# Splitting the adjacency-to-bias conversion between the Pool and Vector engines for the last two slots of each row pair

A Trainium2 kernel in raw Bass, reviewed for correctness before it was run.

## The reference

~~~python
import numpy as np
import jax
import jax.numpy as jnp
def _softmax(x, axis=-1):
    return jax.nn.softmax(x, axis=axis)
def _gelu(x):
    return jax.nn.gelu(x, approximate=True)
def _silu(x):
    return jax.nn.silu(x)
def _sigmoid(x):
    return jax.nn.sigmoid(x)
def _layernorm(x, axis=-1, eps=1e-05):
    m = jnp.mean(x, axis=axis, keepdims=True)
    v = jnp.var(x, axis=axis, keepdims=True)
    return (x - m) / jnp.sqrt(v + eps)
def _scatter_add(tgt, idx, src, axis=0):
    return tgt.at[idx].add(src)
def _segment_sum(src, seg, n):
    return jax.ops.segment_sum(src, seg, n)
kernel_name = 'mk_adj_preln_d1_adj_r2_a637f5'
def setup_inputs(seed: int=0):
    np.random.seed(seed)
    _w = jnp.asarray
    def _rec_inputs():
        import jax
        import jax.numpy as jnp
        _gk = jax.random.key(seed)
        x = -0.0005207 + 1.001 * jax.random.normal(jax.random.fold_in(_gk, 1), (4096, 256), jnp.float32)
        _a = jax.random.bernoulli(jax.random.fold_in(_gk, 2), 0.00390625, (4096, 4096))
        _af = _a.astype(jnp.float32)
        adj = _af
        return (x, adj)
    x, adj = _rec_inputs()
    def _L0_gnn_setup():
        import jax, jax.numpy as jnp
        import numpy as np
        N = 2048
        INPUT_DIM = 256
        KEY_DIM = 64
        OUT_DIM = 256
        N_HEADS = 8
        IDENTITY_BIAS = 0.01
        MASK_VAL = 1e+16
        def _xavier(key, shape, gain=np.sqrt(2.0)):
            std = gain * np.sqrt(2.0 / (shape[-2] + shape[-1]))
            return jax.random.normal(key, shape, dtype=jnp.float32) * np.float32(std)
        key = jax.random.key(seed)
        kx, ka, kk, kq, kv, ko = jax.random.split(key, 6)
        node_matrix = jax.random.normal(kx, (N, INPUT_DIM), dtype=jnp.float32)
        adjacency_matrix = jax.random.bernoulli(ka, 0.01, (N, N)).astype(jnp.float32)
        Wks = _xavier(kk, (N_HEADS, INPUT_DIM, KEY_DIM))
        Wqs = _xavier(kq, (N_HEADS, INPUT_DIM, KEY_DIM))
        Wvs = _xavier(kv, (N_HEADS, INPUT_DIM, KEY_DIM))
        Wo = _xavier(ko, (N_HEADS, KEY_DIM, OUT_DIM))
        return {'node_matrix': node_matrix, 'adjacency_matrix': adjacency_matrix, 'Wks': Wks, 'Wqs': Wqs, 'Wvs': Wvs, 'Wo': Wo}
    _L0_gnn_all = _L0_gnn_setup()
    _L0_gnn_in = {k: v for k, v in _L0_gnn_all.items() if k in ('Wks', 'Wqs', 'Wvs', 'Wo')}
    del _L0_gnn_all
    return {'x': x, 'adj': adj, 'L0_gnn_Wks': _L0_gnn_in['Wks'], 'L0_gnn_Wqs': _L0_gnn_in['Wqs'], 'L0_gnn_Wvs': _L0_gnn_in['Wvs'], 'L0_gnn_Wo': _L0_gnn_in['Wo']}
def reference(x, adj, L0_gnn_Wks, L0_gnn_Wqs, L0_gnn_Wvs, L0_gnn_Wo):
    import jax
    import jax.numpy as jnp
    def _L0_gnn_ref(node_matrix, adjacency_matrix, Wks, Wqs, Wvs, Wo):
        import jax, jax.numpy as jnp
        import numpy as np
        N = 2048
        INPUT_DIM = 256
        KEY_DIM = 64
        OUT_DIM = 256
        N_HEADS = 8
        IDENTITY_BIAS = 0.01
        MASK_VAL = 1e+16
        def _xavier(key, shape, gain=np.sqrt(2.0)):
            std = gain * np.sqrt(2.0 / (shape[-2] + shape[-1]))
            return jax.random.normal(key, shape, dtype=jnp.float32) * np.float32(std)
        n = node_matrix.shape[0]
        kd = Wks.shape[-1]
        eye = jnp.eye(n, dtype=node_matrix.dtype)
        adj = jnp.maximum(adjacency_matrix, eye)
        q = jnp.einsum('nd,hdk->hnk', node_matrix, Wqs)
        k = jnp.einsum('nd,hdk->hnk', node_matrix, Wks)
        v = jnp.einsum('nd,hdk->hnk', node_matrix, Wvs)
        scores = jnp.einsum('hqk,hmk->hqm', q, k) * kd ** (-0.5)
        scores = scores + IDENTITY_BIAS * eye - MASK_VAL * (1.0 - adj)
        att = jax.nn.softmax(scores, axis=-1)
        return jnp.einsum('hqm,hmk,hko->qo', att, v, Wo)
    h = jnp.maximum(_layernorm(x, axis=-1), 0.0)
    x = x + _L0_gnn_ref(h, adj, L0_gnn_Wks, L0_gnn_Wqs, L0_gnn_Wvs, L0_gnn_Wo)
    return x
_drawn_inputs = setup_inputs
def setup_inputs(seed=0):
    import zlib
    import numpy as np
    out = dict(_drawn_inputs(seed))
    spreads = {}
    factors = {}
    for name, (base, spread) in spreads.items():
        noise = np.random.default_rng([zlib.crc32(name.encode()), seed]).standard_normal(out[name].shape)
        drawn = base * np.exp(spread * noise) if base else spread * noise
        out[name] = jnp.asarray(drawn.astype(out[name].dtype))
    for name, factor in factors.items():
        out[name] = (out[name] * factor).astype(out[name].dtype)
    return out
~~~

## The kernel before

This version passed the check below.

~~~python
from contextlib import ExitStack
import concourse.bass as bass
from concourse import mybir
from concourse.alu_op_type import AluOpType as ALU
ACT = mybir.ActivationFunctionType
AX_X = mybir.AxisListType.X
F32 = mybir.dt.float32
F32R = mybir.dt.float32r
BF16 = mybir.dt.bfloat16
N, D, HEADS, KD = 4096, 256, 8, 64
P = 128
DC = D // P
GROUP = 4
GROUPS = HEADS // GROUP
QT = 2
QW = QT * P
PAIRS = N // QW
STEPS = PAIRS * GROUP
MT = N // P
SLOT = 1024
SPT = N // SLOT
SLOTS = QT * SPT
LATE = 16
LC = N - LATE * P
TS = (MT - LATE) // 2
QUAD = P // 32
HALVES = 2
SP_MOVES = [[((j - d) % QUAD, j) for j in range(2 * half, 2 * half + 2) for d in (1, 3)] for half in range(HALVES)]
POOL_MOVES = [[((j - d) % QUAD, j) for j in range(2 * half, 2 * half + 2) for d in (0, 2)] for half in range(HALVES)]
MOVED = 16 * len(SP_MOVES[0])
OWN_EVERY = SLOT // QW
RING = 4
BANK = 512
CH = 512
CR = CH // P
NC = N // CH
EPS = 1e-5
SCALE = float(KD) ** -0.5
IDENTITY_BIAS = 0.01
MASK_VAL = 1e16
LOWEST = -3.0e38
PIECES = [(LC, N), (0, SLOT), (SLOT, LC)]
NE = len(PIECES)
START = 1
PT_START = 2
def count(i, h, per, extra):
    return i * (GROUP * per) + (h * per + extra)
def staged_in(j):
    return divmod(j - SPT, HALVES)
def ring_used(s):
    if s >= RING:
        return s - RING + 1 + RING
    return [b for b in range(TS) if b % RING == s][-1] + 1 - TS + RING
def wait_apart(engine, sem, value, passed):
    engine.wait_ge(sem, value)
    engine.sem_inc(passed, 1)
def group_programs(nc, sem, g, before, x, hT, adj, bias, Wk, Wq, Wv, Wo, base, result, t):
    (K2, V, S, B, PT, QH, QL, hq, wq, wo, O, Oodd, RB, acc, res, ident, notI, diag, mx, negm, sums, den, rden,
     stats, mv, rstd, half, xb, hc, wk, wv, psS, psT, psO, psP, rden_scratch, ones_set, consts) = t
    norm = g == 0
    heads = slice(g * GROUP, (g + 1) * GROUP)
    x_v = x.rearrange("(n r p) d -> n p r d", p=P, r=CR)
    psK = [[psS[pair][:, b * BANK:(b + 1) * BANK] for b in range(2)] for pair in range(GROUP // 2)]
    psV = [psO, psP]
    x_in = [sem(f"x_in{g}{b}") for b in range(2)]
    h_in = [sem(f"h_in{g}{b}") for b in range(2)]
    h_out = [sem(f"h_out{g}{b}") for b in range(2)]
    (w_in, wqo_in, half_set, stat1, aggr, var_ready, rstd_ready, normed, x_transposed, h_ready, k_proj, v_proj, k_hi, k_lo,
     v_act, v_dve) = (sem(f"{s}{g}") for s in (
         "w_in", "wqo_in", "half_set", "stat1", "aggr", "var_ready", "rstd_ready", "normed", "x_transposed", "h_ready",
         "k_proj", "v_proj", "k_hi", "k_lo", "v_act", "v_dve"))
    hq_in, base_in, stored = sem(f"hq_in{g}"), sem(f"base_in{g}"), sem(f"stored{g}")
    dve_passed, pool_passed = sem(f"dve_passed{g}"), sem(f"pool_passed{g}")
    late_moved = [[sem(f"late_moved{g}{q}{half}") for half in range(HALVES)] for q in range(QT)]
    late_sent = [[sem(f"late_sent{g}{q}{half}") for half in range(HALVES)] for q in range(QT)]
    adj_in = [[sem(f"adj_in{g}{q}{k}") for k in range(SPT)] for q in range(QT)]
    bias_kept = sem(f"bias_kept{g}")
    res_free = sem(f"res_free{g}")
    (bias_conv, bias_ready, q_proj, q_hi, q_lo, scores_ready, slot_masked, row_ready, probs_ready,
     transposed, pt_act, pt_free, o_ready, projected, summed, den_ready, head_added,
     late_transposed, late_used, odd_copied, o_summed, rden_stored, rden_in) = (
        sem(f"{s}{g}") for s in (
            "bias_conv", "bias_ready", "q_proj", "q_hi", "q_lo", "scores_ready", "slot_masked", "row_ready",
            "probs_ready", "transposed", "pt_act", "pt_free", "o_ready", "projected", "summed", "den_ready",
            "head_added", "late_transposed", "late_used", "odd_copied", "o_summed",
            "rden_stored", "rden_in"))
    def chunks(engine, body):
        with engine.Fori(0, NC // 2 - 1) as i:
            for b in range(2):
                body(i, b, True, True)
        body(NC // 2 - 1, 0, True, False)
        body(NC // 2 - 1, 1, False, False)
    def after(i, b):
        return (i, 1) if b == 0 else (i + 1, 0)
    def query_psum(first):
        return psT[0] if first else psP
    def wait_taken(engine, i, h, s):
        engine.wait_ge(pt_act, count(i, h, TS, s + 1 + PT_START))
    def T1(h):
        return S[:, (h + 1) % 2, 1, N - QT * LATE * P:N].rearrange("p (q n) -> p q n", q=QT)
    def last_step(i, h):
        return (i, h - 1) if h else (i - 1, GROUP - 1)
    def late_blocks(h, q, qi, qj):
        part = LATE * 32
        return (T1(h)[qi * 32:(qi + 1) * 32, q, qj * part:(qj + 1) * part],
                S[qj * 32:(qj + 1) * 32, h % 2, q, LC + qi * part:LC + (qi + 1) * part])
    def steps(engine, body):
        for h in range(GROUP):
            body(0, h, True, True, h > 0)
        with engine.Fori(1, PAIRS - 1) as i:
            for h in range(GROUP):
                body(i, h, True, True, True)
        for h in range(GROUP):
            body(PAIRS - 1, h, h + 1 < GROUP, h + 2 < GROUP, True)
    if not norm:
        late_used_before, late_moved_before, late_sent_before, slot_masked_before, projected_before, o_summed_before, head_added_before, bias_kept_before = before
    def sync_program(sp):
        def load_hq(i):
            sp.dma_start(hq[:, :, :], hT[:, :, bass.ds(i * QW, QW)]).then_inc(hq_in, 16)
        def load_x(i, b):
            sp.dma_start(xb[b], x_v[bass.ds(i * 2 + b, 1), :, :, :].rearrange("a p r d -> p (a r) d")).then_inc(x_in[b], 16)
        def load_h(i, b):
            sp.dma_start(hc[b], hT[:, :, bass.ds((i * 2 + b) * CH, CH)]).then_inc(h_in[b], 16)
        def load_bias(i, q, k):
            rows = bias[bass.ds(i * QW + q * P, P), k * SLOT:(k + 1) * SLOT]
            sp.dma_start(B[:, q, k * SLOT:(k + 1) * SLOT], rows).then_inc(adj_in[q][k], 16)
        def next_bias(i, q, k):
            sp.wait_ge(slot_masked, count(i, 0, SLOTS, q * SPT + k + 1 - SLOTS))
            load_bias(i, q, k)
        def keep_bias(i):
            sp.wait_ge(bias_ready, i * SLOTS + SLOTS)
            for q in range(QT):
                sp.dma_start(bias[bass.ds(i * QW + q * P, P), :], B[:, q, :]).then_inc(bias_kept, 16)
        load = load_x if norm else load_h
        if not norm:
            sp.wait_ge(late_used_before, STEPS - 1)
        load(0, 0)
        if not norm:
            for q in range(QT):
                for half in range(HALVES):
                    sp.wait_ge(late_moved_before[q][half], MOVED * STEPS)
                    sp.wait_ge(late_sent_before[q][half], MOVED * STEPS)
        for w, dst in ((Wk, wk), (Wv, wv)):
            for c in range(DC):
                sp.dma_start(dst[:, c, :].rearrange("p (h k) -> p h k", k=KD),
                             w[heads, c * P:(c + 1) * P, :].rearrange("h p k -> p h k")).then_inc(w_in, 16)
        load(0, 1)
        if not norm:
            sp.wait_ge(projected_before, STEPS + START)
        for c in range(DC):
            sp.dma_start(wq[:, c, :].rearrange("p (h k) -> p h k", k=KD),
                         Wq[heads, c * P:(c + 1) * P, :].rearrange("h p k -> p h k")).then_inc(wqo_in, 16)
        Wo_v = Wo[heads, :, :].rearrange("(a e) k d -> e k a d", e=2)
        for e in range(2):
            sp.dma_start(wo[e * KD:(e + 1) * KD, :, :], Wo_v[e]).then_inc(wqo_in, 16)
        if not norm:
            sp.wait_ge(bias_kept_before, 16 * QT * PAIRS)
            for q in range(QT):
                for k in range(SPT):
                    sp.wait_ge(slot_masked_before, SLOTS * STEPS + q * SPT + k + 1 - SLOTS)
                    load_bias(0, q, k)
        with sp.Fori(0, NC // 2 - 1) as i:
            for b in range(2):
                if norm:
                    sp.wait_ge(x_transposed, i * 2 + b + 1)
                else:
                    sp.wait_ge(v_proj, i * 4 + (2 * b + 2 + START))
                load(i + 1, b)
        if norm:
            sp.wait_ge(h_out[0], 16 * (1 + START))
        load_hq(0)
        if norm:
            for b in range(2):
                sp.wait_ge(h_out[b], 16 * (NC // 2 + START))
        sp.sem_inc(rden_stored, 16 * START)
        def move_late(i, h, q):
            sp.wait_ge(late_transposed, count(i, h, QT, q + 1))
            for half in range(HALVES):
                for qi, qj in SP_MOVES[half]:
                    src, dst = late_blocks(h, q, qi, qj)
                    sp.dma_start(dst, src).then_inc(late_moved[q][half], 16)
        def step(i, h, nxt, nxt2, prev):
            more = not (isinstance(i, int) and i == PAIRS - 1)
            bias_step = more and not norm and h == GROUP - 2
            move_late(i, h, 0)
            if bias_step:
                for k in range(2):
                    next_bias(i + 1, 0, k)
            move_late(i, h, 1)
            if bias_step:
                for k in range(2, SPT):
                    next_bias(i + 1, 0, k)
                for k in range(2):
                    next_bias(i + 1, 1, k)
            sp.wait_ge(den_ready, count(i, h, 1, 1))
            sp.dma_start(rden_scratch[h % 2], rden[:, :]).then_inc(rden_stored, 16)
            sp.wait_ge(rden_stored, count(i, h, 16, 16 + 16 * START))
            sp.wait_ge(o_ready, count(i, h, 1, START))
            sp.dma_start(RB[:, :], rden_scratch[h % 2].rearrange("p q -> (p q)").partition_broadcast(KD)).then_inc(rden_in, 16)
            if bias_step:
                for k in range(2, SPT):
                    next_bias(i + 1, 1, k)
            if norm and h == 0:
                keep_bias(i)
            if h == 1 and more:
                sp.wait_ge(q_proj, count(i, 4, 1, 0))
                load_hq(i + 1)
        steps(sp, step)
    def gpsimd_program(pool):
        def load_adj(i, q, k, first=False):
            if not first:
                if q == 0 and k == 0:
                    wait_apart(pool, bias_kept, i * (16 * QT), pool_passed)
                pool.wait_ge(slot_masked, count(i, 0, SLOTS, q * SPT + k + 1 - SLOTS))
            rows = adj[bass.ds(i * QW + q * P, P), k * SLOT:(k + 1) * SLOT]
            pool.dma_start(B[:, q, k * SLOT:(k + 1) * SLOT], rows).then_inc(adj_in[q][k], 16)
        def convert(i, q, k, own_slot):
            wait_apart(pool, adj_in[q][k], i * 16 + 16, pool_passed)
            part = B[:, q, k * SLOT:(k + 1) * SLOT]
            done = nc.gpsimd.tensor_scalar(part, part, -1.0, MASK_VAL / SCALE, ALU.add, ALU.mult)
            if k == own_slot:
                done.then_inc(bias_conv, 1)
                pool.wait_ge(bias_conv, i * QT + q + 1)
                own = B[:, q, bass.ds(i * QW + q * P, P)]
                done = nc.gpsimd.tensor_tensor(own, own, notI[:, :], ALU.mult)
            done.then_inc(bias_ready, 1)
        def move_late(i, h, q):
            wait_apart(pool, late_transposed, count(i, h, QT, q + 1), pool_passed)
            for half in range(HALVES):
                for qi, qj in POOL_MOVES[half]:
                    src, dst = late_blocks(h, q, qi, qj)
                    pool.dma_start(dst, src).then_inc(late_sent[q][half], 16)
        def load_base(i):
            pool.dma_start(acc[:, :, :], base[bass.ds(i * QW, QW), :].rearrange("(a p) d -> p a d", p=P)).then_inc(base_in, 16)
        def store(i):
            pool.wait_ge(head_added, count(i, GROUP - 1, 1, 1 + START))
            pool.dma_start(result[bass.ds(i * QW, QW), :].rearrange("(a p) d -> p a d", p=P), res[:, :, :]).then_inc(stored, 16)
        def inverse_deviation(i, b):
            pool.wait_ge(var_ready, i * 2 + (b + 1))
            nc.gpsimd.tensor_tensor(rstd[:, b, :], mv[:, b, :, 1], half[:, :], ALU.pow).then_inc(rstd_ready, 1)
        def constants():
            nc.gpsimd.memset(ident[:, :], 0.0).then_inc(ones_set, 1)
            nc.gpsimd.memset(notI[:, :], 1.0).then_inc(ones_set, 1)
            nc.gpsimd.memset(diag[:, :], 0.0).then_inc(ones_set, 1)
            pool.wait_ge(ones_set, 3)
            for m, fill in ((ident, 1.0), (notI, 0.0), (diag, IDENTITY_BIAS)):
                nc.gpsimd.affine_select(out=m[:, :], in_=m[:, :], compare_op=ALU.not_equal, fill=fill, base=0,
                                        pattern=[[-1, P]], channel_multiplier=1).then_inc(consts, 1)
            pool.wait_ge(consts, 3)
        pool.sem_inc(res_free, START)
        if norm:
            constants()
            pool.wait_ge(half_set, 1)
            inverse_deviation(0, 0)
            inverse_deviation(0, 1)
        if norm:
            for q in range(QT):
                for k in range(SPT):
                    load_adj(0, q, k, True)
            with pool.Fori(1, NC // 2) as i:
                for b in range(2):
                    inverse_deviation(i, b)
            for q in range(QT):
                for k in range(SPT):
                    convert(0, q, k, 0)
        load_base(0)
        def step(i, h, more, prev, own_slot):
            adj_step, adj_rest = more and norm and h == GROUP - 2, more and norm and h == GROUP - 1
            move_late(i, h, 0)
            if adj_rest:
                for k in range(2):
                    convert(i + 1, 1, k, own_slot)
            move_late(i, h, 1)
            if prev and h == 1:
                store(i - 1)
                load_base(i)
            if prev and h == 2:
                pool.wait_ge(stored, i * 16)
                pool.sem_inc(res_free, 1)
            if adj_step:
                for k in range(SPT):
                    load_adj(i + 1, 0, k)
                for half_ in range(2):
                    for k in (2 * half_, 2 * half_ + 1):
                        convert(i + 1, 0, k, own_slot)
                    for k in (2 * half_, 2 * half_ + 1):
                        load_adj(i + 1, 1, k)
            if adj_rest:
                for k in range(2, SPT):
                    convert(i + 1, 1, k, own_slot)
        for h in range(GROUP):
            step(0, h, True, False, 0)
        for own_slot in range(SPT):
            with pool.Fori(max(1, OWN_EVERY * own_slot - 1), OWN_EVERY * (own_slot + 1) - 1) as i:
                for h in range(GROUP):
                    step(i, h, True, True, own_slot)
        for h in range(GROUP):
            step(PAIRS - 1, h, False, True, 0)
        store(PAIRS - 1)
        pool.wait_ge(stored, 16 * PAIRS)
    def tensor_program(pe):
        def transpose_x(i, b):
            pe.wait_ge(normed, i * 2 + (b + 1))
            pe.wait_ge(h_ready, i * 2 + (b + START))
            for c in range(DC):
                for r in range(CR):
                    last = nc.tensor.transpose(psT[c][:, r * P:(r + 1) * P], xb[b][:, r, c * P:(c + 1) * P], ident[:, :])
            last.then_inc(x_transposed, 1)
        def keys_values(i, b, nxt, nxt2):
            if norm:
                pe.wait_ge(h_ready, i * 2 + (b + 1 + START))
            else:
                pe.wait_ge(h_in[b], i * 16 + 16)
            for pair in range(GROUP // 2):
                if not norm:
                    pe.wait_ge(slot_masked_before, SLOTS * STEPS)
                pe.wait_ge(k_lo, i * (2 * GROUP) + (b * GROUP + 2 * (pair + 1)))
                for c in range(DC):
                    last = nc.tensor.matmul(psK[pair][b], wk[:, c, pair * P:(pair + 1) * P], hc[b][:, c, :],
                                            start=(c == 0), stop=(c == DC - 1))
                last.then_inc(k_proj, 1)
            if norm and nxt:
                transpose_x(*after(i, b))
            if not nxt:
                pe.wait_ge(wqo_in, 16 * (DC + 2))
                query(0, 0, True, True, first=True)
            for u, read in ((0, v_act), (1, v_dve)):
                if not norm:
                    pe.wait_ge(o_summed_before if u == 0 else head_added_before, STEPS + START)
                pe.wait_ge(read, i * 2 + (b + START))
                for a in range(2):
                    m = 2 * u + a
                    for c in range(DC):
                        last = nc.tensor.matmul(psV[u][:, a * 256:(a + 1) * 256], hc[b][:, c, m * P:(m + 1) * P],
                                                wv[:, c, :], start=(c == 0), stop=(c == DC - 1))
                last.then_inc(v_proj, 1)
        def query(i, h, wait_hq, free, first=False):
            if wait_hq:
                pe.wait_ge(hq_in, i * 16 + 16)
            pe.wait_ge(q_lo, count(i, h, 1, 0))
            if not free:
                pe.wait_ge(head_added, count(i, h, 1, START - 4))
            for c in range(DC):
                last = nc.tensor.matmul(query_psum(first)[:, 0:QW], wq[:, c, h * KD:(h + 2) * KD], hq[:, c, :],
                                        start=(c == 0), stop=(c == DC - 1))
            last.then_inc(q_proj, 2)
        def scores(i, h, j, first=False):
            q, k = divmod(j, SPT)
            if j == 0:
                pe.wait_ge(q_hi, count(i, h, 1, 1))
                pe.wait_ge(q_lo, count(i, h, 1, 1))
            if not (first and j < 2):
                pe.wait_ge(slot_masked, count(i, h, SLOTS, j - 1))
            for part, hi in ((QH, True), (QL, False)):
                for b in range(SLOT // BANK):
                    col = k * SLOT + b * BANK
                    last = nc.tensor.matmul(psS[j % 2][:, b * BANK:(b + 1) * BANK], part[:, h, q * P:(q + 1) * P],
                                            K2[:, h, col:col + BANK], start=hi, stop=not hi)
            last.then_inc(scores_ready, 1)
        def transposes(i, h, s):
            for e, (first_key, _) in enumerate(PIECES):
                if first_key == 2 * s * P:
                    pe.wait_ge(probs_ready, count(i, h, QT * NE, NE + e + 1))
            wait_taken(pe, i, h, s - 2)
            for a in range(2):
                for q in range(QT):
                    col = (2 * s + a) * P
                    last = nc.tensor.transpose(psT[s % 2][:, a * QW + q * P:a * QW + (q + 1) * P],
                                               S[:, h % 2, q, col:col + P], ident[:, :])
            last.then_inc(transposed, 1)
        def values(i, h, s):
            wait_taken(pe, i, h, s)
            if s == 0:
                pe.wait_ge(o_summed, count(i, h, 1, START))
            for a in range(2):
                last = nc.tensor.matmul(psO[a * KD:(a + 1) * KD, 0:QW], V[:, 2 * s + a, h * KD:(h + 1) * KD],
                                        PT[:, s % RING, a * QW:(a + 1) * QW], start=(s == 0), stop=(s == TS - 1))
            last.then_inc(pt_free, 1)
        def values_late(i, h, tiles):
            if tiles[0] == 0:
                for q in range(QT):
                    for half in range(HALVES):
                        pe.wait_ge(late_moved[q][half], count(i, h, MOVED, MOVED))
                        pe.wait_ge(late_sent[q][half], count(i, h, MOVED, MOVED))
            PTL = S[:, h % 2, :, LC:N].rearrange("p q (i m a) -> p m q i a", i=QUAD, a=32)
            for m in tiles:
                half_ = m % 2
                last = nc.tensor.matmul(psO[half_ * KD:(half_ + 1) * KD, 0:QW], V[:, MT - LATE + m, h * KD:(h + 1) * KD],
                                        PTL[:, m, :, :, :], start=False, stop=False)
            if tiles[-1] == LATE - 1:
                last.then_inc(late_used, 1)
        def project(i, h):
            pe.wait_ge(o_ready, count(i, h, 1, 1 + START))
            pe.wait_ge(head_added, count(i, h, 1, START - 1))
            for q in range(QT):
                last = nc.tensor.matmul(psP[:, q * D:(q + 1) * D], O[:, q * P:(q + 1) * P], wo[:, h // 2, :], start=True, stop=True)
            last.then_inc(projected, 2)
        def step(i, h, nxt, nxt2, prev):
            i1, h1 = (i, h + 1) if h + 1 < GROUP else (i + 1, 0)
            i2, h2 = (i, h + 2) if h + 2 < GROUP else (i + 1, h + 2 - GROUP)
            for s in range(4):
                transposes(i, h, s)
                if nxt:
                    scores(i1, h1, 2 + s)
                if s == 1 and nxt2 and h % 2 == 0:
                    query(i2, h2, h2 == 0, isinstance(i, int) and i == 0 and h == 0)
            for s in range(4):
                values(i, h, s)
            for s in range(4, 6):
                transposes(i, h, s)
                if nxt:
                    scores(i1, h1, 2 + s)
            transposes(i, h, 6)
            transposes(i, h, 7)
            if nxt2:
                scores(i2, h2, 0)
            if prev and h % 2 == 0:
                if nxt2:
                    pe.wait_ge(q_lo, count(i2, h2, 1, 2))
                project(*last_step(i, h))
            if nxt2:
                scores(i2, h2, 1)
            values_late(i, h, range(LATE))
            for s in range(4, TS):
                values(i, h, s)
        pe.sem_inc(v_proj, START)
        pe.wait_ge(w_in, 16 * 2 * DC)
        if norm:
            pe.wait_ge(consts, 3)
            transpose_x(0, 0)
        chunks(pe, keys_values)
        pe.sem_inc(pt_free, RING)
        pe.sem_inc(projected, START)
        pe.wait_ge(k_lo, NC * GROUP + 2 * GROUP)
        pe.wait_ge(v_act, NC + START)
        pe.wait_ge(v_dve, NC + START)
        for j in range(SLOTS):
            scores(0, 0, j, True)
        scores(0, 1, 0)
        scores(0, 1, 1)
        steps(pe, step)
        project(PAIRS - 1, GROUP - 1)
    def scalar_program(act):
        def relu(i, b):
            act.wait_ge(x_transposed, i * 2 + (b + 1))
            if not (isinstance(i, int) and i == b == 0):
                act.wait_ge(v_proj, i * 4 + (2 * b - 2 + START))
            act.wait_ge(h_out[b], i * 16 + 16 * START)
            for c in range(DC):
                last = nc.scalar.activation(hc[b][:, c, :], psT[c][:, :], ACT.Relu)
            last.then_inc(h_ready, 1)
            act.wait_ge(h_ready, i * 2 + (b + 1 + START))
            act.dma_start(hT[:, :, bass.ds((i * 2 + b) * CH, CH)], hc[b]).then_inc(h_out[b], 16)
        def keys_values(i, b, nxt, nxt2):
            for h in range(GROUP):
                act.wait_ge(k_proj, i * GROUP + (b * (GROUP // 2) + h // 2 + 1))
                rows = slice(h % 2 * KD, (h % 2 + 1) * KD)
                nc.scalar.activation(K2[0:KD, h, bass.ds((i * 2 + b) * CH, CH)], psK[h // 2][b][rows, :], ACT.Copy).then_inc(k_hi, 1)
            if norm and nxt:
                relu(*after(i, b))
            if not nxt:
                query_hi(0, 0, True)
            act.wait_ge(v_proj, i * 4 + (2 * b + 1 + START))
            nc.scalar.activation(V[:, bass.ds((i * 2 + b) * CR, 2), :], psV[0][:, :].rearrange("p (a n) -> p a n", a=2),
                                 ACT.Copy).then_inc(v_act, 1)
        def query_hi(i, h, first=False):
            act.wait_ge(q_proj, count(i, h, 1, 2))
            for e in range(2):
                for half_ in range(2):
                    last = nc.scalar.activation(QH[half_ * KD:(half_ + 1) * KD, h + e, :], query_psum(first)[e * KD:(e + 1) * KD, 0:QW],
                                                ACT.Copy)
            last.then_inc(q_hi, 2)
        def exps(i, h, q, e):
            if e == 0:
                act.wait_ge(row_ready, count(i, h, QT, q + 1))
            part = S[:, h % 2, q, PIECES[e][0]:PIECES[e][1]]
            nc.scalar.activation(part, part, ACT.Exp, bias=negm[:, h % 2, q:q + 1],
                                 accum_out=sums[:, h % 2, q, e:e + 1]).then_inc(probs_ready, 1)
        def take_slot(i, h, s):
            act.wait_ge(transposed, count(i, h, TS, s + 1))
            act.wait_ge(pt_free, count(i, h, TS, ring_used(s)))
            nc.scalar.activation(PT[:, s % RING, :], psT[s % 2][:, :], ACT.Copy).then_inc(pt_act, 1)
        def step(i, h, nxt, nxt2, prev):
            i1, h1 = (i, h + 1) if h + 1 < GROUP else (i + 1, 0)
            i2, h2 = (i, h + 2) if h + 2 < GROUP else (i + 1, h + 2 - GROUP)
            take_slot(i, h, 0)
            exps(i, h, 1, NE - 1)
            take_slot(i, h, 1)
            take_slot(i, h, 2)
            if nxt2 and h % 2 == 0:
                query_hi(i2, h2)
            take_slot(i, h, 3)
            if nxt:
                exps(i1, h1, 0, 0)
            take_slot(i, h, 4)
            if nxt:
                exps(i1, h1, 0, 1)
            take_slot(i, h, 5)
            if nxt:
                exps(i1, h1, 0, 2)
            take_slot(i, h, 6)
            take_slot(i, h, 7)
            if nxt:
                exps(i1, h1, 1, 0)
                exps(i1, h1, 1, 1)
            act.wait_ge(pt_free, count(i, h, TS, TS + RING))
            act.wait_ge(o_ready, count(i, h, 1, START))
            nc.scalar.activation(Oodd[:, :], psO[KD:2 * KD, 0:QW], ACT.Copy).then_inc(odd_copied, 1)
        act.sem_inc(v_act, START)
        if norm:
            act.sem_inc(h_ready, START)
            for b in range(2):
                act.sem_inc(h_out[b], 16 * START)
            relu(0, 0)
        chunks(act, keys_values)
        act.sem_inc(pt_act, PT_START)
        for k in range(NE):
            exps(0, 0, 0, k)
        for k in range(NE - 1):
            exps(0, 0, 1, k)
        steps(act, step)
    def vector_program(dve):
        def statistics(i, b):
            dve.wait_ge(x_in[b], i * 16 + 16)
            for r in range(CR):
                nc.vector.bn_stats(stats[:, b, r, :], xb[b][:, r, :]).then_inc(stat1, 1)
            wait_apart(dve, stat1, i * (2 * CR) + (b + 1) * CR, dve_passed)
            for r in range(CR):
                nc.vector.bn_aggr(mv[:, b, r, :], stats[:, b, r, :]).then_inc(aggr, 1)
            dve.wait_ge(aggr, i * (2 * CR) + (b + 1) * CR)
            nc.vector.tensor_scalar(mv[:, b, :, 1], mv[:, b, :, 1], EPS, None, ALU.add).then_inc(var_ready, 1)
        def normalise(i, b):
            dve.wait_ge(rstd_ready, i * 2 + (b + 1))
            for r in range(CR):
                last = nc.vector.tensor_scalar(xb[b][:, r, :], xb[b][:, r, :], mv[:, b, r, 0:1],
                                               rstd[:, b, r:r + 1], ALU.subtract, ALU.mult)
            last.then_inc(normed, 1)
        def keys_values(i, b, nxt, nxt2):
            if norm and nxt:
                normalise(*after(i, b))
            for h in range(GROUP):
                if h == 2 and norm and nxt2:
                    statistics(i + 1, b)
                dve.wait_ge(k_hi, i * (2 * GROUP) + (b * GROUP + h + 1))
                rows = slice(h % 2 * KD, (h % 2 + 1) * KD)
                cols = bass.ds((i * 2 + b) * CH, CH)
                nc.vector.tensor_tensor(K2[KD:2 * KD, h, cols], psK[h // 2][b][rows, :], K2.bitcast(F32)[0:KD, h, cols],
                                        ALU.subtract).then_inc(k_lo, 1)
            if not nxt:
                for e in range(2):
                    query_lo(0, 0, e, True)
            dve.wait_ge(v_proj, i * 4 + (2 * b + 2 + START))
            nc.vector.tensor_copy(V[:, bass.ds((i * 2 + b) * CR + 2, 2), :],
                                  psV[1][:, :].rearrange("p (a n) -> p a n", a=2)).then_inc(v_dve, 1)
        def query_lo(i, h, e, first=False):
            dve.wait_ge(q_hi, count(i, h, 1, 2))
            for half_ in range(2):
                rows = slice(half_ * KD, (half_ + 1) * KD)
                last = nc.vector.tensor_tensor(QL[rows, h + e, :], query_psum(first)[e * KD:(e + 1) * KD, 0:QW],
                                               QH.bitcast(F32)[rows, h + e, :], ALU.subtract)
            last.then_inc(q_lo, 1)
        def mask(i, h, j, first=False):
            q, k = divmod(j, SPT)
            if h == 0 and norm:
                dve.wait_ge(bias_ready, i * SLOTS + (j + 1))
            if h == 0 and not norm:
                dve.wait_ge(adj_in[q][k], i * 16 + 16)
            if not first and j >= SPT:
                tq, half = staged_in(j)
                dve.wait_ge(late_moved[tq][half], count(i, h, MOVED, 0))
                dve.wait_ge(late_sent[tq][half], count(i, h, MOVED, 0))
            wait_apart(dve, scores_ready, count(i, h, SLOTS, j + 1), dve_passed)
            part = S[:, h % 2, q, k * SLOT:(k + 1) * SLOT]
            nc.vector.tensor_tensor_reduce(out=part, in0=psS[j % 2][:, :], in1=B[:, q, k * SLOT:(k + 1) * SLOT],
                                           scale=SCALE, scalar=LOWEST, op0=ALU.add, op1=ALU.max,
                                           accum_out=mx[:, h % 2, q, k:k + 1]).then_inc(slot_masked, 1)
            if k == SPT - 1:
                dve.wait_ge(slot_masked, count(i, h, SLOTS, j + 1))
                own = S[:, h % 2, q, bass.ds(i * QW + q * P, P)]
                nc.vector.tensor_tensor(own, own, diag[:, :], ALU.add)
                nc.vector.tensor_reduce(negm[:, h % 2, q:q + 1], mx[:, h % 2, q, :], AX_X, ALU.max,
                                        negate=True).then_inc(row_ready, 1)
        def transpose_late(i, h, q, before):
            dve.wait_ge(probs_ready, count(i, h, QT * NE, q * NE + 1))
            if before:
                if q == 0:
                    dve.wait_ge(transposed, count(i, h, TS, 0))
                else:
                    dve.wait_ge(late_used, count(i, h, 1, 0))
            src = S[:, h % 2, q, LC:N].rearrange("p (n b) -> p n b", b=32)
            dst = T1(h)[:, q, :].rearrange("p (j m a) -> p m j a", j=QUAD, a=32)
            nc.vector.transpose(dst, src).then_inc(late_transposed, 1)
        def denominators(i, h):
            dve.wait_ge(probs_ready, count(i, h, QT * NE, QT * NE))
            nc.vector.tensor_reduce(den[:, :], sums[:, h % 2, :, :], AX_X, ALU.add).then_inc(summed, 1)
            dve.wait_ge(summed, count(i, h, 1, 1))
            dve.wait_ge(rden_stored, count(i, h, 16, 16 * START))
            nc.vector.reciprocal(rden[:, :], den[:, :]).then_inc(den_ready, 1)
        def sum_halves(i, h):
            dve.wait_ge(odd_copied, count(i, h, 1, 1))
            nc.vector.tensor_tensor(Oodd[:, :], psO[0:KD, 0:QW], Oodd[:, :], ALU.add).then_inc(o_summed, 1)
            dve.wait_ge(o_summed, count(i, h, 1, 1 + START))
            dve.wait_ge(rden_in, count(i, h, 16, 16))
            dve.wait_ge(projected, count(i, h, 1, START - h % 2))
            half_ = h % 2
            nc.vector.tensor_tensor(O[half_ * KD:(half_ + 1) * KD, :].rearrange("k (q p) -> k q p", q=QT),
                                    Oodd[:, :].rearrange("k (q p) -> k q p", q=QT),
                                    RB[:, :].rearrange("k (p q) -> k q p", q=QT), ALU.mult).then_inc(o_ready, 1)
        def add_heads(i, h):
            dve.wait_ge(projected, count(i, h, 1, 1 + START))
            if h == 1:
                dve.wait_ge(base_in, i * 16 + 16)
            else:
                dve.wait_ge(head_added, count(i, h, 1, START - 1))
            if h == GROUP - 1:
                dve.wait_ge(res_free, i + START)
            dst = res if h == GROUP - 1 else acc
            nc.vector.tensor_tensor(dst[:, :, :], psP[:, :].rearrange("p (q d) -> p q d", q=QT), acc[:, :, :],
                                    ALU.add).then_inc(head_added, 2)
        def step(i, h, nxt, nxt2, prev):
            i1, h1 = (i, h + 1) if h + 1 < GROUP else (i + 1, 0)
            i2, h2 = (i, h + 2) if h + 2 < GROUP else (i + 1, h + 2 - GROUP)
            if nxt:
                mask(i1, h1, 2)
                mask(i1, h1, 3)
            if prev:
                sum_halves(*last_step(i, h))
            if nxt:
                mask(i1, h1, 4)
                mask(i1, h1, 5)
            if nxt2 and h % 2 == 0:
                query_lo(i2, h2, 0)
                query_lo(i2, h2, 1)
            denominators(i, h)
            if h % 2 and not (isinstance(i, int) and i == 0 and h == 1):
                add_heads(*((i, 1) if h == 3 else (i - 1, 3)))
            if nxt:
                mask(i1, h1, 6)
                mask(i1, h1, 7)
            if nxt:
                transpose_late(i1, h1, 0, True)
            if nxt2:
                mask(i2, h2, 0)
                mask(i2, h2, 1)
            if nxt:
                transpose_late(i1, h1, 1, True)
        dve.sem_inc(k_lo, 2 * GROUP)
        dve.sem_inc(v_dve, START)
        if norm:
            nc.vector.memset(half[:, :], -0.5).then_inc(half_set, 1)
            statistics(0, 0)
            normalise(0, 0)
            statistics(0, 1)
        chunks(dve, keys_values)
        dve.sem_inc(head_added, START)
        dve.sem_inc(o_summed, START)
        dve.sem_inc(o_ready, START)
        if norm:
            dve.wait_ge(consts, 3)
            for b in range(2):
                dve.wait_ge(h_out[b], 16 * (NC // 2 + START))
        for j in range(SLOTS):
            mask(0, 0, j, first=True)
        for q in range(QT):
            transpose_late(0, 0, q, False)
        mask(0, 1, 0)
        mask(0, 1, 1)
        steps(dve, step)
        sum_halves(PAIRS - 1, GROUP - 1)
        add_heads(PAIRS - 1, GROUP - 1)
    return ((sync_program, gpsimd_program, tensor_program, scalar_program, vector_program),
            (late_used, late_moved, late_sent, slot_masked, projected, o_summed, head_added, bias_kept))
def build(nc, x, adj, Wk, Wq, Wv, Wo, out):
    hT = nc.dram_tensor("hT_scratch", [P, DC, N], F32, kind="Internal").ap()
    bias = nc.dram_tensor("bias_scratch", [N, N], BF16, kind="Internal").ap()
    rden_scratch = nc.dram_tensor("rden_scratch", [2, P, QT], F32, kind="Internal").ap()
    partial = nc.dram_tensor("partial_scratch", [N, D], F32, kind="Internal").ap()
    with ExitStack() as ctx:
        def sb(name, shape, dt=F32):
            return ctx.enter_context(nc.sbuf_tensor(name, shape, dt))
        def sem(name):
            return ctx.enter_context(nc.semaphore(name))
        K2 = sb("K2", [P, GROUP, N], F32R)
        V = sb("V", [P, MT, GROUP * KD])
        S = sb("S", [P, 2, QT, N])
        B = sb("B", [P, QT, N], BF16)
        PT = sb("PT", [P, RING, 2 * QW])
        QH = sb("QH", [P, GROUP, QW], F32R)
        QL = sb("QL", [P, GROUP, QW], F32R)
        hq = sb("hq", [P, DC, QW])
        wq = sb("wq", [P, DC, GROUP * KD])
        wo = sb("wo", [P, GROUP // 2, D])
        O = sb("O", [P, QW])
        Oodd = sb("Oodd", [KD, QW])
        RB = sb("RB", [KD, QW])
        acc = sb("acc", [P, QT, D])
        res = sb("res", [P, QT, D])
        ident = sb("ident", [P, P])
        notI = sb("notI", [P, P], BF16)
        diag = sb("diag", [P, P])
        mx = sb("mx", [P, 2, QT, SPT])
        negm = sb("negm", [P, 2, QT])
        sums = sb("sums", [P, 2, QT, NE])
        den = sb("den", [P, QT])
        rden = sb("rden", [P, QT])
        stats = sb("stats", [P, 2, CR, 6])
        mv = sb("mv", [P, 2, CR, 2])
        rstd = sb("rstd", [P, 2, CR])
        half = sb("half", [P, CR])
        psS = [ctx.enter_context(nc.psum_tensor(f"psS{j}", [P, SLOT], F32)) for j in range(2)]
        psT = [ctx.enter_context(nc.psum_tensor(f"psT{j}", [P, BANK], F32)) for j in range(2)]
        psO = ctx.enter_context(nc.psum_tensor("psO", [P, BANK], F32))
        psP = ctx.enter_context(nc.psum_tensor("psP", [P, BANK], F32))
        xb = [S[:, 1, 0, b * 1024:(b + 1) * 1024].rearrange("p (r d) -> p r d", d=D) for b in range(2)]
        hc = [S[:, 0, 0, b * 1024:(b + 1) * 1024].rearrange("p (c n) -> p c n", c=DC) for b in range(2)]
        wk = S[:, 0, 1, 0:512].rearrange("p (c n) -> p c n", c=DC)
        wv = S[:, 0, 1, 512:1024].rearrange("p (c n) -> p c n", c=DC)
        ones_set, consts = sem("ones_set"), sem("consts")
        tiles = (K2, V, S, B, PT, QH, QL, hq, wq, wo, O, Oodd, RB, acc, res, ident, notI, diag, mx, negm, sums, den, rden,
                 stats, mv, rstd, half, xb, hc, wk, wv, psS, psT, psO, psP, rden_scratch, ones_set, consts)
        programs, before = [], None
        for g in range(GROUPS):
            program, before = group_programs(nc, sem, g, before, x, hT, adj, bias, Wk, Wq, Wv, Wo, x if g == 0 else partial,
                                             out if g == GROUPS - 1 else partial, tiles)
            programs.append(program)
        with nc.Block() as block:
            @block.sync
            def _(sp):
                for sync_program, _, _, _, _ in programs:
                    sync_program(sp)
            @block.gpsimd
            def _(pool):
                for _, gpsimd_program, _, _, _ in programs:
                    gpsimd_program(pool)
            @block.tensor
            def _(pe):
                for _, _, tensor_program, _, _ in programs:
                    tensor_program(pe)
            @block.scalar
            def _(act):
                for _, _, _, scalar_program, _ in programs:
                    scalar_program(act)
            @block.vector
            def _(dve):
                for _, _, _, _, vector_program in programs:
                    vector_program(dve)
def kernel(x, adj, L0_gnn_Wks, L0_gnn_Wqs, L0_gnn_Wvs, L0_gnn_Wo):
    import concourse.bacc as bacc
    import numpy as np
    from concourse.bass_utils import run_bass_kernel_spmd
    nc = bacc.Bacc("TRN2", target_bir_lowering=False, num_devices=1)
    arrays, args = {}, []
    for name, a in (("x", x), ("adj", adj), ("Wk", L0_gnn_Wks), ("Wq", L0_gnn_Wqs), ("Wv", L0_gnn_Wvs), ("Wo", L0_gnn_Wo)):
        a = np.ascontiguousarray(a)
        arrays[f"in_{name}"] = a
        args.append(nc.dram_tensor(f"in_{name}", a.shape, mybir.dt.from_np(a.dtype), kind="ExternalInput").ap())
    out = nc.dram_tensor("out", [N, D], F32, kind="ExternalOutput").ap()
    build(nc, *args, out)
    r = run_bass_kernel_spmd(nc, [arrays], core_ids=[0])
    return r.results[0]["out"]
~~~

## The change

In the first head group the Pool engine converted all eight bias slots of every row pair from adjacency values to additive mask values. The change leaves the first six there and has the Vector engine convert the last two, in place, just before it masks head 0 with them. When the diagonal of the second row block falls in those two slots, Pool first writes ones on it with `notI` and a new `eye` constant, so that the ordinary conversion yields zero there. New semaphores `self_added` and `bias_rest` carry the hand-over from Pool to Vector and from Vector to the DMA that stores the bias.

~~~diff
--- before.py
+++ after.py
@@ -24,8 +24,10 @@
 LC = N - LATE * P
 TS = (MT - LATE) // 2
 QUAD = P // 32
 HALVES = 2
+REST = 2
+TAKEN = SLOTS - REST
 SP_MOVES = [[((j - d) % QUAD, j) for j in range(2 * half, 2 * half + 2) for d in (1, 3)] for half in range(HALVES)]
 POOL_MOVES = [[((j - d) % QUAD, j) for j in range(2 * half, 2 * half + 2) for d in (0, 2)] for half in range(HALVES)]
 MOVED = 16 * len(SP_MOVES[0])
 OWN_EVERY = SLOT // QW
@@ -54,9 +56,9 @@
 def wait_apart(engine, sem, value, passed):
     engine.wait_ge(sem, value)
     engine.sem_inc(passed, 1)
 def group_programs(nc, sem, g, before, x, hT, adj, bias, Wk, Wq, Wv, Wo, base, result, t):
-    (K2, V, S, B, PT, QH, QL, hq, wq, wo, O, Oodd, RB, acc, res, ident, notI, diag, mx, negm, sums, den, rden,
+    (K2, V, S, B, PT, QH, QL, hq, wq, wo, O, Oodd, RB, acc, res, ident, notI, eye, diag, mx, negm, sums, den, rden,
      stats, mv, rstd, half, xb, hc, wk, wv, psS, psT, psO, psP, rden_scratch, ones_set, consts) = t
     norm = g == 0
     heads = slice(g * GROUP, (g + 1) * GROUP)
     x_v = x.rearrange("(n r p) d -> n p r d", p=P, r=CR)
@@ -75,8 +77,9 @@
     late_sent = [[sem(f"late_sent{g}{q}{half}") for half in range(HALVES)] for q in range(QT)]
     adj_in = [[sem(f"adj_in{g}{q}{k}") for k in range(SPT)] for q in range(QT)]
     bias_kept = sem(f"bias_kept{g}")
     res_free = sem(f"res_free{g}")
+    self_added, bias_rest = sem(f"self_added{g}"), sem(f"bias_rest{g}")
     (bias_conv, bias_ready, q_proj, q_hi, q_lo, scores_ready, slot_masked, row_ready, probs_ready,
      transposed, pt_act, pt_free, o_ready, projected, summed, den_ready, head_added,
      late_transposed, late_used, odd_copied, o_summed, rden_stored, rden_in) = (
         sem(f"{s}{g}") for s in (
@@ -127,9 +130,10 @@
         def next_bias(i, q, k):
             sp.wait_ge(slot_masked, count(i, 0, SLOTS, q * SPT + k + 1 - SLOTS))
             load_bias(i, q, k)
         def keep_bias(i):
-            sp.wait_ge(bias_ready, i * SLOTS + SLOTS)
+            sp.wait_ge(bias_ready, i * TAKEN + TAKEN)
+            sp.wait_ge(bias_rest, i * REST + REST)
             for q in range(QT):
                 sp.dma_start(bias[bass.ds(i * QW + q * P, P), :], B[:, q, :]).then_inc(bias_kept, 16)
         load = load_x if norm else load_h
         if not norm:
@@ -223,8 +227,18 @@
                 pool.wait_ge(bias_conv, i * QT + q + 1)
                 own = B[:, q, bass.ds(i * QW + q * P, P)]
                 done = nc.gpsimd.tensor_tensor(own, own, notI[:, :], ALU.mult)
             done.then_inc(bias_ready, 1)
+        def add_self(i, own_slot):
+            if own_slot < SPT - REST:
+                pool.sem_inc(self_added, 1)
+                return
+            q = QT - 1
+            wait_apart(pool, adj_in[q][own_slot], i * 16 + 16, pool_passed)
+            own = B[:, q, bass.ds(i * QW + q * P, P)]
+            nc.gpsimd.tensor_tensor(own, own, notI[:, :], ALU.mult).then_inc(bias_conv, 1)
+            wait_apart(pool, bias_conv, i * QT + q + 1, pool_passed)
+            nc.gpsimd.tensor_tensor(own, own, eye[:, :], ALU.add).then_inc(self_added, 1)
         def move_late(i, h, q):
             wait_apart(pool, late_transposed, count(i, h, QT, q + 1), pool_passed)
             for half in range(HALVES):
                 for qi, qj in POOL_MOVES[half]:
@@ -240,14 +254,15 @@
             nc.gpsimd.tensor_tensor(rstd[:, b, :], mv[:, b, :, 1], half[:, :], ALU.pow).then_inc(rstd_ready, 1)
         def constants():
             nc.gpsimd.memset(ident[:, :], 0.0).then_inc(ones_set, 1)
             nc.gpsimd.memset(notI[:, :], 1.0).then_inc(ones_set, 1)
+            nc.gpsimd.memset(eye[:, :], 0.0).then_inc(ones_set, 1)
             nc.gpsimd.memset(diag[:, :], 0.0).then_inc(ones_set, 1)
-            pool.wait_ge(ones_set, 3)
-            for m, fill in ((ident, 1.0), (notI, 0.0), (diag, IDENTITY_BIAS)):
+            pool.wait_ge(ones_set, 4)
+            for m, fill in ((ident, 1.0), (notI, 0.0), (eye, 1.0), (diag, IDENTITY_BIAS)):
                 nc.gpsimd.affine_select(out=m[:, :], in_=m[:, :], compare_op=ALU.not_equal, fill=fill, base=0,
                                         pattern=[[-1, P]], channel_multiplier=1).then_inc(consts, 1)
-            pool.wait_ge(consts, 3)
+            pool.wait_ge(consts, 4)
         pool.sem_inc(res_free, START)
         if norm:
             constants()
             pool.wait_ge(half_set, 1)
@@ -259,19 +274,21 @@
                     load_adj(0, q, k, True)
             with pool.Fori(1, NC // 2) as i:
                 for b in range(2):
                     inverse_deviation(i, b)
-            for q in range(QT):
-                for k in range(SPT):
-                    convert(0, q, k, 0)
+            for j in range(TAKEN):
+                convert(0, j // SPT, j % SPT, 0)
+            add_self(0, 0)
         load_base(0)
         def step(i, h, more, prev, own_slot):
             adj_step, adj_rest = more and norm and h == GROUP - 2, more and norm and h == GROUP - 1
             move_late(i, h, 0)
             if adj_rest:
-                for k in range(2):
+                for k in range(SPT - REST):
                     convert(i + 1, 1, k, own_slot)
             move_late(i, h, 1)
+            if adj_rest:
+                add_self(i + 1, own_slot)
             if prev and h == 1:
                 store(i - 1)
                 load_base(i)
             if prev and h == 2:
@@ -284,11 +301,8 @@
                     for k in (2 * half_, 2 * half_ + 1):
                         convert(i + 1, 0, k, own_slot)
                     for k in (2 * half_, 2 * half_ + 1):
                         load_adj(i + 1, 1, k)
-            if adj_rest:
-                for k in range(2, SPT):
-                    convert(i + 1, 1, k, own_slot)
         for h in range(GROUP):
             step(0, h, True, False, 0)
         for own_slot in range(SPT):
             with pool.Fori(max(1, OWN_EVERY * own_slot - 1), OWN_EVERY * (own_slot + 1) - 1) as i:
@@ -425,9 +439,9 @@
                 values(i, h, s)
         pe.sem_inc(v_proj, START)
         pe.wait_ge(w_in, 16 * 2 * DC)
         if norm:
-            pe.wait_ge(consts, 3)
+            pe.wait_ge(consts, 4)
             transpose_x(0, 0)
         chunks(pe, keys_values)
         pe.sem_inc(pt_free, RING)
         pe.sem_inc(projected, START)
@@ -560,10 +574,16 @@
                                                QH.bitcast(F32)[rows, h + e, :], ALU.subtract)
             last.then_inc(q_lo, 1)
         def mask(i, h, j, first=False):
             q, k = divmod(j, SPT)
-            if h == 0 and norm:
-                dve.wait_ge(bias_ready, i * SLOTS + (j + 1))
+            if h == 0 and norm and j < TAKEN:
+                dve.wait_ge(bias_ready, i * TAKEN + (j + 1))
+            if h == 0 and norm and j >= TAKEN:
+                dve.wait_ge(self_added, i + 1)
+                wait_apart(dve, adj_in[q][k], i * 16 + 16, dve_passed)
+                part = B[:, q, k * SLOT:(k + 1) * SLOT]
+                nc.vector.tensor_scalar(part, part, -1.0, MASK_VAL / SCALE, ALU.add, ALU.mult).then_inc(bias_rest, 1)
+                dve.wait_ge(bias_rest, i * REST + (j + 1 - TAKEN))
             if h == 0 and not norm:
                 dve.wait_ge(adj_in[q][k], i * 16 + 16)
             if not first and j >= SPT:
                 tq, half = staged_in(j)
@@ -655,9 +675,9 @@
         dve.sem_inc(head_added, START)
         dve.sem_inc(o_summed, START)
         dve.sem_inc(o_ready, START)
         if norm:
-            dve.wait_ge(consts, 3)
+            dve.wait_ge(consts, 4)
             for b in range(2):
                 dve.wait_ge(h_out[b], 16 * (NC // 2 + START))
         for j in range(SLOTS):
             mask(0, 0, j, first=True)
@@ -696,8 +716,9 @@
         acc = sb("acc", [P, QT, D])
         res = sb("res", [P, QT, D])
         ident = sb("ident", [P, P])
         notI = sb("notI", [P, P], BF16)
+        eye = sb("eye", [P, P], BF16)
         diag = sb("diag", [P, P])
         mx = sb("mx", [P, 2, QT, SPT])
         negm = sb("negm", [P, 2, QT])
         sums = sb("sums", [P, 2, QT, NE])
@@ -715,9 +736,9 @@
         hc = [S[:, 0, 0, b * 1024:(b + 1) * 1024].rearrange("p (c n) -> p c n", c=DC) for b in range(2)]
         wk = S[:, 0, 1, 0:512].rearrange("p (c n) -> p c n", c=DC)
         wv = S[:, 0, 1, 512:1024].rearrange("p (c n) -> p c n", c=DC)
         ones_set, consts = sem("ones_set"), sem("consts")
-        tiles = (K2, V, S, B, PT, QH, QL, hq, wq, wo, O, Oodd, RB, acc, res, ident, notI, diag, mx, negm, sums, den, rden,
+        tiles = (K2, V, S, B, PT, QH, QL, hq, wq, wo, O, Oodd, RB, acc, res, ident, notI, eye, diag, mx, negm, sums, den, rden,
                  stats, mv, rstd, half, xb, hc, wk, wv, psS, psT, psO, psP, rden_scratch, ones_set, consts)
         programs, before = [], None
         for g in range(GROUPS):
             program, before = group_programs(nc, sem, g, before, x, hT, adj, bias, Wk, Wq, Wv, Wo, x if g == 0 else partial,
~~~

## The check

The check is the build for the chip, then a run in the instruction-level simulator with its race detector on. The run must end, and the outputs must be finite and agree with the reference within bounds. The ways it can end:

A. it passes
B. a data race: two accesses to the same memory (SBUF, PSUM or DRAM) that nothing orders, a PSUM bank conflict among them
C. a semaphore race: a wait that different increments can meet, or an increment or clear that is not ordered with a wait and can change what the wait sees
D. deadlock or hang: instructions wait on each other for ever, whether the build finds the cycle, the simulator stops, or the run times out
E. NaN or inf turns up in an output or on the way
F. wrong values: finite, but they differ from the reference by more than the check allows
G. a read of memory that was never written or still holds another tile's data, or an access out of bounds
H. the build refuses the kernel: no space, an operand or instruction that the hardware rules do not allow, or a check of the builder such as low-precision accumulation
I. the chip stops the program with an error

## The review, before the run

Numbers first: SPT=4, SLOTS=8, REST=2, TAKEN=6, PAIRS=16. The moved slots are j=6 and 7, that is `B[:, 1, 2048:4096]`. Pair i has its own slot at i//4.

**B, columns of the moved slots.** The writers are the adjacency DMA, `add_self` on Pool and the new `tensor_scalar` on Vector. The readers are the four masks of the pair and `keep_bias`.
- Load to convert: `wait_apart(dve, adj_in[q][k], i * 16 + 16, dve_passed)`.
- Diagonal fix to convert: `dve.wait_ge(self_added, i + 1)`.
- Convert to mask: `dve.wait_ge(bias_rest, i * REST + (j + 1 - TAKEN))`, which is 2i+1 and 2i+2.
- Convert to store: `sp.wait_ge(bias_rest, i * REST + REST)`, beside `bias_ready` at 6i+6. `add_self` is covered through `self_added` and then `bias_rest`.
- Next load: `load_adj(i+1, 1, k)` waits for the mask of (i, head 3, slot 4+k). Pool has already waited for `bias_kept` at its q=0, k=0 load. Both the masks and the store are therefore finished.

**Which path fixes the diagonal.** For q=0 all four slots still pass through `convert`. For q=1 with own_slot 0 or 1, `convert` fixes the diagonal and `add_self` only raises the semaphore. For own_slot 2 or 3, `add_self` fixes it. The Pool loops cover i+1 = 1–3, 4–7, 8–11 and 12–15, matching i//4. At i=8 the own column is 2176, inside slot 2.

**Semaphore counts.**
- `bias_ready`: six per pair, in j order. The prologue's `convert(0, j // SPT, j % SPT, 0)` gives the same order.
- `bias_conv`: two per pair on either path, and the wait at 2i+2 matches.
- `self_added`: one per pair. It comes from `sem_inc` for pairs 0–7 and from the add's completion for pairs 8–15. The immediate increments all precede the completion ones, so no early increment stands in for a pending add.
- `bias_rest`: two per pair. The next pair's increments need a load issued after `bias_kept`, so SP has passed its wait.
- `adj_in[1][2..3]`: Pool no longer always waits on these. Vector does, and the next DMA on the semaphore waits for a later `slot_masked`.

**Deadlock.** Vector reaches `mask(i, 0, 6)` in step (i-1, 3). Pool issued those loads in step (i-1, 2), after masks that Vector completes in its own step (i-1, 2). `add_self(i)` follows `move_late(i-1, 3, 1)`, whose transpose Vector finishes at the end of step (i-1, 2). `keep_bias(i)` runs in SP step (i, 0), later still. No cycle closes, and the prologue runs the same chain for pair 0.

**Constants.** There are four memsets, then `wait_ge(ones_set, 4)`, then four selects. All three `consts` waits (Pool, PE, Vector) now ask for 4. `eye` stands in the same position in both tuples.

**Numerics.** `adj*notI+eye` is exact in bf16 on 0 and 1. Subtracting one gives 0 on the diagonal and on edges, and -1 elsewhere. Scaling by 8e16 and rounding to bf16 match the old result. The in-place `tensor_scalar` uses identical input and output patterns, so it has no partial overlap.

**Group 1** still loads the stored bias and does not enter the new branches. Its extra semaphores stay unused, as its `bias_ready` already did.

**Space.** `eye` adds 256 bytes per partition. The SBUF tensors total about 211,900 bytes unpadded, against about 208 KiB, which is the usable figure the Trainium skill's SBUF page gives. It fits with about 1 KiB spare. Semaphores rise from 138 to 142, below the hardware's 256.

**Least trusted place:** the Pool-to-Vector hand-over of B around `self_added`, where a sequencer increment and a completion increment share one count. Its order holds at the 7-to-8 transition. The thin SBUF margin comes next.

Chances: A 0.87, B 0.03, C 0.03, D 0.02, E 0.005, F 0.015, G 0.005, H 0.02, I 0.005.

Forecast: A

## The result

The version passed the check. It also gave the right result on a Trainium2 chip.

## An earlier try

An earlier version of this change deadlocked:

~~~text
DeadlockException: Deadlock detected!
simulate(): machine quiescent with 21 timeline(s) still parked — deadlock:
  core 0 I-10696: parked on SemWait { wait: SyncWait { sync_type: semaphore, id: 150, ant_name: Some("bias_conv0"), wait_mode: sem_ge_reg, wait_value: None, wait_reg: Some("Pool_tmp_1805") }, receive_overhead_ns: 8 }
  core 0 I-357: parked on SemWait { wait: SyncWait { sync_type: semaphore, id: 165, ant_name: Some("den_ready0"), wait_mode: sem_ge_reg, wait_value: None, wait_reg: Some("SP_tmp_293") }, receive_overhead_ns: 0 }
  core 0 I-4233: parked on DeviceAcquire { device: Engine { engine: PE, component: WAIT_STAGE }, role: OTHER, parts: DeviceParts { mask: 65535, mode: 0 } }
  core 0 I-4233: parked on SemWait { wait: SyncWait { sync_type: semaphore, id: 156, ant_name: Some("slot_masked0"), wait_mode: sem_ge_reg, wait_value: None, wait_reg: Some("PE_tmp_4230") }, receive_overhead_ns: 29 }
  core 0 I-4234: parked on DeviceAcquire { device: Engine { engine: PE, component: WAIT_STAGE }, role: OTHER, parts: DeviceParts { mask: 65535, mode: 0 } }
[cut]
~~~

From that version to this one:

~~~diff
--- before.py
+++ after.py
@@ -78,7 +78,7 @@
     adj_in = [[sem(f"adj_in{g}{q}{k}") for k in range(SPT)] for q in range(QT)]
     bias_kept = sem(f"bias_kept{g}")
     res_free = sem(f"res_free{g}")
-    self_cleared, self_added, bias_rest = sem(f"self_cleared{g}"), sem(f"self_added{g}"), sem(f"bias_rest{g}")
+    self_added, bias_rest = sem(f"self_added{g}"), sem(f"bias_rest{g}")
     (bias_conv, bias_ready, q_proj, q_hi, q_lo, scores_ready, slot_masked, row_ready, probs_ready,
      transposed, pt_act, pt_free, o_ready, projected, summed, den_ready, head_added,
      late_transposed, late_used, odd_copied, o_summed, rden_stored, rden_in) = (
@@ -235,8 +235,8 @@
             q = QT - 1
             wait_apart(pool, adj_in[q][own_slot], i * 16 + 16, pool_passed)
             own = B[:, q, bass.ds(i * QW + q * P, P)]
-            nc.gpsimd.tensor_tensor(own, own, notI[:, :], ALU.mult).then_inc(self_cleared, 1)
-            wait_apart(pool, self_cleared, i * 1 + (1 - (SPT - REST) * OWN_EVERY), pool_passed)
+            nc.gpsimd.tensor_tensor(own, own, notI[:, :], ALU.mult).then_inc(bias_conv, 1)
+            wait_apart(pool, bias_conv, i * QT + q + 1, pool_passed)
             nc.gpsimd.tensor_tensor(own, own, eye[:, :], ALU.add).then_inc(self_added, 1)
         def move_late(i, h, q):
             wait_apart(pool, late_transposed, count(i, h, QT, q + 1), pool_passed)
~~~

## Which parts matter

Each of these was run through the same check:

- the change without its part at lines 429 to 565 (from `pe.wait_ge(consts, 3)`) of the kernel before: deadlocked ("DeadlockException: Deadlock detected! / simulate(): machine quiescent with 25 timeline(s) still parked — deadlock: /   core 0 I-1018: parked on SemWait { wait: SyncWait { sync_type: semaphore, id: 166, ant_name: Some("late_transposed0"), wait_mode: sem_ge_imm, wait_value: Some(1), wait_reg: None }, receive_overhead_ns: 8 }")

## Why

The version passed, and two other runs show which counts carry it.

**`bias_conv` must rise twice per pair.** `convert` waits with `pool.wait_ge(bias_conv, i * QT + q + 1)`, which assumes one increment from each of the two row blocks in every pair.
- For pairs 8 to 15 the own slot of block q=1 is 2 or 3. Pool no longer converts that slot, so only q=0 increments through `convert`.
- Here `add_self` supplies the other one, with `.then_inc(bias_conv, 1)` and a wait for 2i+2. Pair 8 gives 17 and 18, and pair 9 gives 19 and 20.

**The earlier try** put that increment on `self_cleared`. Its own wait was consistent, since i - 7 equals 1 at pair 8, but `bias_conv` lost one count per pair.
- Before pair 8 the count is 16. Pair 8's q=0 raises it to 17 and passes.
- Pair 9's q=0 raises it to 18 and waits for 19. No other instruction increments it before that wait, so Pool stays there. This matches the printed park on `bias_conv0` with a register operand. The trip is counted from the code; the message does not print it.
- In code order, that wait is in Pool step (8, 2), at `convert(9, 0, 2)`. Slots 0 and 1 are done, so `bias_ready` is 54 + 2 = 56.
- Vector passes `mask(9, 0, 0)` and `mask(9, 0, 1)` at the end of step (8, 2). It stops at `mask(9, 0, 2)` early in step (8, 3), which needs 57.
- `denominators(8, 3)` comes later in that Vector step, so SP's wait on `den_ready0` in its step (8, 3) is never met. The root is a missing increment, not a cycle.

**Vector's waits must use the new count.** The run without the part from line 429 to 565 drops the new `mask` code.
- `mask(0, 0, 6)` then waits for `bias_ready` at 7, while Pool's prologue now gives 6.
- In code order, Pool's prologue conversions come first, then `move_late(0, 0, 0)` with its wait for `late_transposed` at 1. Its next `convert` comes only in step (0, 2).
- Vector's `transpose_late(0, 0, q)` follows the prologue masks. Vector waits for a conversion behind Pool's wait, and Pool waits for a transpose behind Vector's wait. The printed park on `late_transposed0` with value 1 fits.

**The new hand-overs**, by reading:
- The diagonal fix comes before the conversion by `dve.wait_ge(self_added, i + 1)`. Pairs 0 to 7 give one `sem_inc` each and pairs 8 to 15 one completion each, in Pool order.
- The conversion comes before the mask by `dve.wait_ge(bias_rest, i * REST + (j + 1 - TAKEN))`. The Trainium skill's page "VectorE: DVE Perf Modes" says that the drain after a Vector operation does not make a read after a write on that engine safe, and that a semaphore removed the stale reads measured, so this line stands between the two although both are on one engine.
- The conversion comes before the store by `sp.wait_ge(bias_rest, i * REST + REST)`. The store comes before the next load by `wait_apart(pool, bias_kept, i * (16 * QT), pool_passed)`.
- Values: `adj*notI+eye` puts 1 on the diagonal, and the ordinary conversion turns that into 0.

**Not settled.** Dropping the `bias_rest`, `self_added` or `adj_in` wait singly was not run. Keeping `consts` at 3 was not run alone: the left-out part changed PE's wait back, but that run ended in the deadlock. Whether `wait_apart` is needed at each new place was not run. Nothing printed shows whether the change saves time.

## On a chip

This version gave the right result on a Trainium2 chip, so the numbers there are shown for the runs made. The skill's pages report stale reads on silicon when a Vector instruction reads what the one before it wrote with no semaphore between; in `mask` the code places the `bias_rest` wait there. The stale read they report on Pool is of partitions that a different core wrote, which the two operations on `own` do not do; the `bias_conv` wait stands between those two as well. Other timings on the chip are covered by nothing shown.

## The review in hindsight

The forecast was right. The deciding step was "`bias_conv`: two per pair on either path, and the wait at 2i+2 matches", because that is exactly the count the earlier try broke and which then hung at pair 9.

The check of `bias_ready` at six per pair, against waits rewritten with `TAKEN`, covers the other run that deadlocked. The deadlock paragraph placed the loads, `add_self` and the masks by step before concluding that no cycle closes; the left-out run turns on order of the same kind, Pool's conversions and late moves against Vector's masks and transposes.

It named the `self_added` hand-over as the least trusted place. The runs shown point instead at `bias_conv` and `bias_ready`, but the review had closed both with numbers. Its sum of about 211,900 bytes for SBUF holds when recounted, and the build accepted the kernel.

## What to carry to other kernels

When part of a producer's work moves to another engine, list every semaphore the old path raised and recount its increments per trip, private ones such as `bias_conv` included. A wait of the form trip times constant can hang if one branch stops incrementing, and not always on the first trip that takes the branch: here pair 8 passed and pair 9 could not. Change the per-trip constant in all waits together, then lay out in code order what each engine must do before the work its neighbour waits for.
